# A change to a kernel

A Trainium2 kernel in raw Bass. Each change is traced through the code before it is run; then its result is given, and at the end why.

## The inputs

The reference program's inputs, by name, type and shape:

~~~text
r_bottom_mlp_out: float32 [2048, 128]
ids: int32 [2048, 27]
tbl_0: float32 [1000, 128]
tbl_1: float32 [12500, 128]
tbl_2: float32 [1000, 128]
tbl_3: float32 [1000, 128]
tbl_4: float32 [125000, 128]
tbl_5: float32 [1000, 128]
tbl_6: float32 [1250, 128]
tbl_7: float32 [1250, 128]
tbl_8: float32 [1000, 128]
tbl_9: float32 [1250, 128]
tbl_10: float32 [1000, 128]
tbl_11: float32 [12500, 128]
tbl_12: float32 [1000, 128]
tbl_13: float32 [12500, 128]
tbl_14: float32 [1000, 128]
tbl_15: float32 [1250, 128]
tbl_16: float32 [1250, 128]
tbl_17: float32 [1000, 128]
tbl_18: float32 [1000, 128]
tbl_19: float32 [12500, 128]
tbl_20: float32 [1250, 128]
tbl_21: float32 [1250, 128]
tbl_22: float32 [1250, 128]
tbl_23: float32 [12500, 128]
tbl_24: float32 [1000, 128]
tbl_25: float32 [1250, 128]
tbl_26: float32 [1000, 128]
W_top1: float32 [607, 512]
b_top1: float32 [512]
W_top2: float32 [512, 256]
b_top2: float32 [256]
W_top3: float32 [256, 1]
~~~

## The kernel

This version passes the check below. Lines that stand in the diff are not repeated here, as marked.

~~~python
import concourse.bass as bass
from concourse import mybir
# ... lines 3 to 53 stand in the diff
    ctx = ExitStack()
    with ctx:
        def sb(name, shape, dt):
# ... lines 57 to 86 stand in the diff
        y = sb("y", [1, BLOCK], fp32)
        ps_build = [ctx.enter_context(nc.psum_tensor(f"ps_build{i}", [128, 512], fp32)) for i in range(2)]
        ps_gram = [ctx.enter_context(nc.psum_tensor(f"ps_gram{i}", [128, 1024], fp32)) for i in range(2)]
        ps_dense = [ctx.enter_context(nc.psum_tensor(f"ps_dense{i}", [128, 512], fp32)) for i in range(2)]
# ... lines 91 to 160 stand in the diff
        def _(pool):
            nc.gpsimd.iota(vocab_i[:, :], pattern=[[1, VB]], base=0, channel_multiplier=VB).then_inc(consts_made, 1)
            nc.gpsimd.memset(ident[:, :], 0.0).then_inc(consts_made, 1)
            pool.wait_ge(consts_made, 2)
            nc.gpsimd.affine_select(out=ident[:, :], in_=ident[:, :], compare_op=ALU.not_equal, fill=1.0, base=0,
# ... lines 166 to 332 stand in the diff
                if s >= 2:
                    pe.wait_ge(emb_done, BUILDS * i + s - 1)
                elif not (isinstance(i, int) and i == 0):
                    pe.wait_ge(emb_done, BUILDS * i)
                return ps_build[s % 2]
            def dense_bank(i, w):
                if w >= 2:
# ... lines 340 to 383 stand in the diff
                    last = nc.tensor.transpose(bank[:, k * JG:(k + 1) * JG], bot[:, k, :], ident[:, :])
                last.then_inc(densed, 1)
                pe.wait_ge(gram_dve, GRAMS * (i + 1))
# ... lines 387 to 442 stand in the diff
    from concourse import mybir as _mybir
    from concourse.bass_utils import run_bass_kernel_spmd as _run
    nc = _bacc.Bacc("TRN2", target_bir_lowering=False, num_devices=1)
    tables = [_np.asarray(inputs[f"tbl_{f}"]) for f in range(FEATURES)]
    ids = _np.asarray(inputs["ids"])
    w1 = _np.asarray(inputs["W_top1"])
    gathered, onehot = slots([t.shape[0] for t in tables])
    layouts = {
        "bottom": _np.asarray(inputs["r_bottom_mlp_out"]),
        "ids": ids,
        "ids_onehot": ids[:, onehot].T,
        "w_bottom_a": w1[0:D],
        "w_pairs": w1[pair_rows(gathered + onehot)],
        "w_bottom_b": w1[D + PAIRS:],
        "b1": _np.asarray(inputs["b_top1"]).reshape(H1 // 128, 128).T,
        "w2": _np.asarray(inputs["W_top2"]),
        "b2": _np.asarray(inputs["b_top2"]).reshape(H2 // 128, 128).T,
        "w3": _np.asarray(inputs["W_top3"]).reshape(H2 // 128, 128).T,
    }
    arrays, args = {}, {}
    def operand(name, a):
        a = _np.ascontiguousarray(a)
        arrays[name + "_dram"] = a
        return nc.dram_tensor(name + "_dram", a.shape, _mybir.dt.from_np(a.dtype), kind="ExternalInput").ap()
    for name, a in layouts.items():
        args[name] = operand(name, a)
    args["tables"] = [operand(f"tbl_{f}", t) for f, t in enumerate(tables)]
    args["out"] = nc.dram_tensor("y_dram", (BATCH, 1), _mybir.dt.float32, kind="ExternalOutput").ap()
    dlrm_tower(nc, **args)
    r = _run(nc, [arrays], core_ids=[0])
    return r.results[0]["y_dram"]
~~~

## The check

Each version is built for the chip and then run in the instruction-level simulator with its race detector on. The run must end, and the outputs must be finite and agree with the reference within bounds. A version can fail by a data race, a semaphore race, a deadlock, NaN or inf, wrong values, a read of memory that it has not written, or a refusal by the build. The simulator fills memory that was never written with NaN and refuses most reads of bytes that still belong to an earlier tile.

## Change 1, to the kernel above

~~~diff
--- before.py
+++ after.py
@@ -3,51 +3,70 @@
 from contextlib import ExitStack
 BATCH, FEATURES, D = 2048, 27, 128
 SMALL_VOCAB = 1000
-ONEHOT_TABLES = 7
-BLOCK, TILE = 512, 128
+ONEHOT_TABLES = 8
+BLOCK, HALF, TILE = 512, 256, 128
 BLOCKS, TILES = BATCH // BLOCK, BLOCK // TILE
 PAD = 32
 GROUP = 4
 JG = BLOCK // GROUP
-PAIRS = FEATURES * (FEATURES - 1) // 2
+PG = FEATURES - 1
+PAIRS = FEATURES * PG // 2
 CHUNK = PAIRS // 3
 H1, H2 = 512, 256
+HIGH, LOW = 0, 1
 def slots(vocabs):
     onehot = [f for f in range(FEATURES) if vocabs[f] == SMALL_VOCAB][:ONEHOT_TABLES]
     gathered = [f for f in range(FEATURES) if f not in onehot]
     return gathered, onehot
 def pair_rows(order):
     rows = []
-    for g in range(FEATURES):
+    for g in range(PG):
         for f in range(g + 1, FEATURES):
             a, b = max(order[f], order[g]), min(order[f], order[g])
             rows.append(D + a * (a - 1) // 2 + b)
     return rows
 def dlrm_tower(nc, bottom, ids, ids_onehot, tables, w_bottom_a, w_pairs, w_bottom_b, b1, w2, b2, w3, out):
-    fp32, bf16, i32, i16 = mybir.dt.float32, mybir.dt.bfloat16, mybir.dt.int32, mybir.dt.int16
+    fp32, fp32r, i32 = mybir.dt.float32, mybir.dt.float32r, mybir.dt.int32
     ALU = mybir.AluOpType
     ACT = mybir.ActivationFunctionType
     gathered, onehot = slots([t.shape[0] for t in tables])
     NG, NO = len(gathered), len(onehot)
     VB = 8
     VP = SMALL_VOCAB // VB
+    VP_A = VP // 16 * 16
     FQ = 4
-    TQ = NG // FQ
-    assert NG % FQ == 0 and VP <= 128
-    ID_SLOTS = 2
-    BUILDS = NO + TILES * TQ
+    TQ = (NG + FQ - 1) // FQ
+    OP = NO // 2
+    assert NO % 2 == 0 and VP <= 128
+    def hot_use(half, p):
+        return [("hot", half, p)]
+    def tile_use(t):
+        return [("tile", t, u) for u in range(TQ)]
+    BUILD_ORDER = (hot_use(0, 0) + hot_use(0, 1) + tile_use(0) + hot_use(0, 2) + tile_use(1) + hot_use(0, 3)
+                   + hot_use(1, 0) + hot_use(1, 1) + tile_use(2) + hot_use(1, 2) + hot_use(1, 3) + tile_use(3))
+    BUILDS = len(BUILD_ORDER)
+    assert OP == 4 and BUILDS % 2 == 0
+    def nth(*use):
+        return BUILD_ORDER.index(use)
+    def tile_end(t):
+        return nth("tile", t, TQ - 1) + 1
+    def hot_end(half, p):
+        return nth("hot", half, p) + 1
+    HOTS = 2 * 2 * NO
     GB = 8
     GU = TILE // GROUP // GB
     GRAMS = TILES * GU
-    PG = 4
-    RG = (FEATURES - 1 + PG - 1) // PG
+    GC = GROUP * PG
+    RB = 4
+    RG = (PG + RB - 1) // RB
     M1, M2 = H1 // 128, H2 // 128
     USE_R, USE_G, USE_X = 0, 1, 1 + RG
     USE_1 = USE_X + 3
     USE_2 = USE_1 + M1
     USE_Y = USE_2 + M2
     DENSE = USE_Y + 1
-    reader = (["act"] + ["dve"] * RG + ["act"] * 3 + ["dve", "act"] * (M1 // 2) + ["dve", "act"] * (M2 // 2) + ["act"])
+    reader = ["dve"] + ["dve" if u % 2 == 0 else "act" for u in range(RG)] + ["dve"] * 3 + ["dve"] * M1 + ["act"] * M2 + ["act"]
+    HIGHS = 1 + 3 + M1
     assert DENSE % 2 == 0 and len(reader) == DENSE
     def read_by(engine, upto):
         return reader[:upto].count(engine)
@@ -57,30 +76,35 @@
             return ctx.enter_context(nc.sbuf_tensor(name, shape, dt))
         def sem(name):
             return ctx.enter_context(nc.semaphore(name))
-        embT = sb("embT", [128, BLOCK, PAD], fp32)
-        rows = sb("rows", [128, TILES, NG * D], fp32)
+        KIB = 1024
+        arena_at = (nc.sbuf_base + 31) // 32 * 32
+        arena = sb("arena", [128, 20 * KIB // 4], fp32)
+        def in_arena(name, shape, dt, at):
+            return nc.alloc_sbuf_tensor_at(name, shape, dt, offset=arena_at + at)
+        raw = in_arena("raw", [128, 2, VB * D], fp32, 0)
+        w1p_raw = in_arena("w1p_raw", [CHUNK, 3, H1], fp32, 8 * KIB)
+        w1b_raw = in_arena("w1b_raw", [128, H1], fp32, 14 * KIB)
+        w2_raw = in_arena("w2_raw", [128, M1, H2], fp32, 16 * KIB)
+        gram = in_arena("gram", [128, PG, JG], fp32, 0)
+        h1 = in_arena("h1", [128, 2, M1, BLOCK], fp32r, 0)
+        h2 = in_arena("h2", [128, M2, BLOCK], fp32, 16 * KIB)
+        embT = sb("embT", [128, HALF, PAD], fp32)
+        rows = sb("rows", [128, 2, NG * D], fp32)
         idx = sb("idx", [128, TILES, FEATURES], i32)
-        table = sb("table", [128, NO, 3, VB * D], bf16)
-        id_raw = sb("id_raw", [128, ID_SLOTS, BLOCK], i32)
-        id16 = sb("id16", [128, 2, BLOCK], i16)
-        hot = sb("hot", [128, 2, VB // 2, BLOCK], bf16)
+        table = sb("table", [128, NO, 2, VB * D], fp32r)
+        id_raw = sb("id_raw", [128, 2, 2, HALF], i32)
+        hot = sb("hot", [128, 2, 2, VB // 2, HALF], fp32r)
         vocab_i = sb("vocab_i", [128, VB], i32)
         vocab = sb("vocab", [128, VB], fp32)
         ident = sb("ident", [128, 128], fp32)
-        scratch = sb("scratch", [128, FEATURES * JG], fp32)
-        gram = scratch[:, :].rearrange("p (f j) -> p f j", j=JG)
-        raw = [scratch[0:VP, s * VB * D:(s + 1) * VB * D] for s in range(2)]
-        resid = scratch[0:VP, 2 * VB * D:3 * VB * D]
-        h1 = scratch[:, 0:M1 * BLOCK].rearrange("p (m n) -> p m n", m=M1)
-        h2 = scratch[:, M1 * BLOCK:(M1 + M2) * BLOCK].rearrange("p (m n) -> p m n", m=M2)
         packed = sb("packed", [128, GROUP, PAIRS], fp32)
-        wb = packed[:, 0:2, 0:H1 // 2]
-        pairT = sb("pairT", [CHUNK, 3, BLOCK], fp32)
+        w1b_more = packed[:, 0:2, 0:H1 // 2]
+        pairT = sb("pairT", [CHUNK, 2, 3, BLOCK], fp32r)
         bot = sb("bot", [128, GROUP, D], fp32)
-        botT = sb("botT", [128, BLOCK], fp32)
-        w1p = sb("w1p", [CHUNK, 3, H1], fp32)
-        w1b = sb("w1b", [128, H1], fp32)
-        w2s = sb("w2s", [128, M1, H2], fp32)
+        botT = sb("botT", [128, 2, BLOCK], fp32r)
+        w1p = sb("w1p", [CHUNK, 2, 3, H1], fp32r)
+        w1b = sb("w1b", [128, 2, H1], fp32r)
+        w2s = sb("w2s", [128, 2, M1, H2], fp32r)
         w3s = sb("w3s", [128, M2], fp32)
         b1s = sb("b1s", [128, M1], fp32)
         b2s = sb("b2s", [128, M2], fp32)
@@ -91,70 +115,106 @@
         consts_made = sem("consts_made")
         weights_in = sem("weights_in")
         idx_in = [sem(f"idx_in{t}") for t in range(TILES)]
-        rows_in = [sem(f"rows_in{t}") for t in range(TILES)]
+        rows_in = [sem(f"rows_in{s}") for s in range(2)]
         raw_in = [sem(f"raw_in{s}") for s in range(2)]
-        id_in = [sem(f"id_in{s}") for s in range(ID_SLOTS)]
+        id_in = [sem(f"id_in{s}") for s in range(2)]
         bot_in = sem("bot_in")
-        table_split = sem("table_split")
-        id_cast = sem("id_cast")
+        pad_set = sem("pad_set")
+        table_high = sem("table_high")
+        table_low = sem("table_low")
+        w1b_added = sem("w1b_added")
+        weights_high = sem("weights_high")
+        weights_low = sem("weights_low")
+        loads_begun = sem("loads_begun")
+        gathers_begun = sem("gathers_begun")
         hot_made = sem("hot_made")
         hot_used = sem("hot_used")
-        gathers_begun = sem("gathers_begun")
-        loads_begun = sem("loads_begun")
         built = sem("built")
         emb_done = sem("emb_done")
         grammed = sem("grammed")
         gram_dve = sem("gram_dve")
         gram_act = sem("gram_act")
         densed = sem("densed")
+        relu_done = sem("relu_done")
+        high_made = sem("high_made")
         dense_dve = sem("dense_dve")
         dense_act = sem("dense_act")
-        pad_set = sem("pad_set")
-        w1b_made = sem("w1b_made")
         dve_step = sem("dve_step")
         out_done = sem("out_done")
         dense_read = {"dve": dense_dve, "act": dense_act}
-        id_uses = [len(range(s, NO, ID_SLOTS)) for s in range(ID_SLOTS)]
+        WEIGHT_LOADS = 7
+        def gram_pieces(t, u, k):
+            src = ps_gram[u % 2][PAD * k:PAD * (k + 1), :].rearrange("p (h c) -> p h c", h=2)
+            src = src[:, :, 0:GB // 2 * GC].rearrange("p h (g c) -> p c h g", g=GB // 2)[:, k * PG:(k + 1) * PG]
+            j = (t * GU + u) * GB
+            dst = gram[PAD * k:PAD * (k + 1), :, j:j + GB].rearrange("p f (h g) -> p f h g", h=2)
+            return dst, src
+        def pack_pieces(u):
+            for g in range(u * RB, min((u + 1) * RB, PG)):
+                n = PG - g
+                at = PAIRS - n * (n + 1) // 2
+                src = ps_dense[(USE_G + u) % 2][:, (g % RB) * 128:(g % RB + 1) * 128]
+                yield packed[:, :, at:at + n], src.rearrange("p (k f) -> p k f", k=GROUP)[:, :, g + 1:FEATURES]
         block = ctx.enter_context(nc.Block())
         @block.sync
         def _(sp):
             def load_idx(at, t):
                 sp.dma_start(idx[:, t, :], ids[bass.ds(at, BLOCK), :][t * TILE:(t + 1) * TILE, :]).then_inc(idx_in[t], 16)
-            def load_ids(at, q):
-                src = ids_onehot[q:q + 1, bass.ds(at, BLOCK)].partition_broadcast(128)
-                sp.dma_start(id_raw[:, q % ID_SLOTS, :], src).then_inc(id_in[q % ID_SLOTS], 16)
+            def load_ids(at, n):
+                half, p = n // OP, n % OP
+                src = ids_onehot[2 * p:2 * p + 2, bass.ds(at, BLOCK)][:, half * HALF:(half + 1) * HALF]
+                sp.dma_start(id_raw[:, n % 2, :, :], src.unsqueeze(0).broadcast_to([128, 2, HALF])).then_inc(id_in[n % 2], 16)
             def load_bottom(at):
                 src = bottom[bass.ds(at, BLOCK), :].rearrange("(j k) d -> j k d", k=GROUP)
                 sp.dma_start(bot[:, :, :], src).then_inc(bot_in, 16)
+            def load_table(q):
+                src = tables[onehot[q]].rearrange("(p v) d -> p (v d)", v=VB)
+                sp.dma_start(raw[0:VP_A, q % 2, :], src[0:VP_A, :]).then_inc(raw_in[q % 2], 16)
+                sp.dma_start(raw[VP_A:VP, q % 2, :], src[VP_A:VP, :]).then_inc(raw_in[q % 2], 16)
             def store(i, at):
                 sp.wait_ge(dense_act, read_by("act", DENSE) * (i + 1))
                 sp.sem_inc(loads_begun, 1)
                 sp.dma_start(out[bass.ds(at, BLOCK), :].rearrange("b o -> o b"), y[:, :]).then_inc(out_done, 16)
-            for t in range(TILES):
-                load_idx(0, t)
-            for q in range(NO):
-                if q >= 2:
-                    sp.wait_ge(table_split, q - 1)
-                sp.dma_start(raw[q % 2], tables[onehot[q]].rearrange("(p v) d -> p (v d)", v=VB)).then_inc(raw_in[q % 2], 16)
-                if q >= ID_SLOTS:
-                    sp.wait_ge(id_cast, q - ID_SLOTS + 1)
-                load_ids(0, q)
+            load_idx(0, 0)
+            load_idx(0, 1)
+            load_table(0)
+            load_table(1)
+            load_ids(0, 0)
+            load_ids(0, 1)
+            load_idx(0, 2)
+            load_idx(0, 3)
+            for q in range(2, NO):
+                sp.wait_ge(table_low, q - 1)
+                load_table(q)
             load_bottom(0)
+            for n in range(2, 2 * OP):
+                sp.wait_ge(hot_made, 4 * (n - 1))
+                load_ids(0, n)
             with sp.Fori(1, BLOCKS) as i:
                 at = sp.snap(i * BLOCK)
                 before = sp.snap(i * BLOCK - BLOCK)
-                for t in range(TILES):
-                    sp.wait_ge(rows_in[t], 16 * NG * i)
+                def next_idx(t):
+                    sp.wait_ge(rows_in[t % 2], 16 * NG * (2 * i - 1 + t // 2))
                     sp.sem_inc(loads_begun, 1)
                     load_idx(at, t)
+                def next_ids(n):
+                    sp.wait_ge(hot_made, HOTS * i + 4 * (n - 1))
+                    sp.sem_inc(loads_begun, 1)
+                    load_ids(at, n)
+                next_idx(0)
+                next_idx(1)
+                next_idx(2)
+                next_ids(0)
+                next_ids(1)
+                next_idx(3)
                 sp.wait_ge(densed, DENSE * (i - 1) + USE_R + 1)
                 sp.sem_inc(loads_begun, 1)
                 load_bottom(at)
-                for q in range(NO):
-                    sp.wait_ge(id_cast, NO * i + max(q - ID_SLOTS + 1, 0))
-                    sp.sem_inc(loads_begun, 1)
-                    load_ids(at, q)
+                for n in range(2, OP + 1):
+                    next_ids(n)
                 store(i - 1, before)
+                for n in range(OP + 1, 2 * OP):
+                    next_ids(n)
             store(BLOCKS - 1, BATCH - BLOCK)
             sp.wait_ge(out_done, 16 * BLOCKS)
         @block.gpsimd
@@ -166,167 +226,224 @@
                                     pattern=[[-1, 128]], channel_multiplier=1).then_inc(consts_made, 1)
             def gather(i, t):
                 pool.wait_ge(idx_in[t], 16 * (i + 1))
+                if t >= 2:
+                    pool.wait_ge(built, BUILDS * i + tile_end(t - 2))
+                elif not (isinstance(i, int) and i == 0):
+                    pool.wait_ge(built, BUILDS * (i - 1) + tile_end(t + 2))
                 pool.sem_inc(gathers_begun, 1)
                 for s, f in enumerate(gathered):
                     nc.gpsimd.indirect_dma_start(
-                        rows[:, t, s * D:(s + 1) * D], None, tables[f],
-                        bass.IndirectOffsetOnAxis(idx[:, t, f:f + 1], 0)).then_inc(rows_in[t], 16)
+                        rows[:, t % 2, s * D:(s + 1) * D], None, tables[f],
+                        bass.IndirectOffsetOnAxis(idx[:, t, f:f + 1], 0)).then_inc(rows_in[t % 2], 16)
             for t in range(TILES):
                 gather(0, t)
             with pool.Fori(1, BLOCKS) as i:
                 for t in range(TILES):
-                    pool.wait_ge(built, BUILDS * (i - 1) + NO + TQ * (t + 1))
                     gather(i, t)
         @block.vector
         def _(dve):
-            chain = [0]
-            def link(ins):
-                chain[0] += 1
-                ins.then_inc(dve_step, 1)
-                dve.wait_ge(dve_step, chain[0])
+            def low_part(dst, whole, high):
+                return nc.vector.tensor_tensor(dst, whole, high.bitcast(fp32), ALU.subtract)
             def split_table(q):
-                dve.wait_ge(raw_in[q % 2], 16 * (q // 2 + 1))
-                t = raw[q % 2]
-                link(nc.vector.tensor_copy(table[0:VP, q, 0, :], t))
-                link(nc.vector.tensor_tensor(resid, t, table[0:VP, q, 0, :], ALU.subtract))
-                link(nc.vector.tensor_copy(table[0:VP, q, 1, :], resid))
-                nc.vector.tensor_tensor(table[0:VP, q, 2, :], resid, table[0:VP, q, 1, :],
-                                        ALU.subtract).then_inc(table_split, 1)
-            def make_hot(i, q):
-                s = q % ID_SLOTS
-                dve.wait_ge(id_in[s], 16 * (id_uses[s] * i + q // ID_SLOTS + 1))
-                nc.vector.tensor_copy(id16[:, q % 2, :], id_raw[:, s, :]).then_inc(id_cast, 1)
-                dve.wait_ge(id_cast, NO * i + q + 1)
-                for half in range(2):
-                    first = isinstance(i, int) and q == 0
-                    if half == 0 and not first:
-                        dve.wait_ge(hot_used, NO * i + q)
-                    if half == 1 and q > 0:
-                        dve.wait_ge(built, BUILDS * i + q)
-                    if half == 1 and q == 0 and not first:
-                        dve.wait_ge(built, BUILDS * i - BUILDS + NO)
-                    for v in range(VB // 2):
-                        n = half * VB // 2 + v
-                        last = nc.vector.tensor_scalar(hot[0:VP, half, v, :], id16[0:VP, q % 2, :], vocab[0:VP, n:n + 1],
-                                                       None, ALU.is_equal)
-                    last.then_inc(hot_made, 1)
+                dve.wait_ge(table_high, q + 1)
+                low_part(table[0:VP, q, LOW, :], raw[0:VP, q % 2, :], table[0:VP, q, HIGH, :]).then_inc(table_low, 1)
+            def make_hot(i, half, p):
+                n = half * OP + p
+                first = isinstance(i, int) and i == 0
+                dve.wait_ge(id_in[n % 2], 16 * (OP * i + n // 2 + 1))
+                for q in range(2):
+                    for v0 in range(2):
+                        part = 2 * q + v0
+                        if n > 0 and part < 3:
+                            dve.wait_ge(hot_used, 3 * (2 * OP * i + n - 1) + part + 1)
+                        elif n > 0:
+                            dve.wait_ge(built, BUILDS * i + hot_end((n - 1) // OP, (n - 1) % OP))
+                        elif not first and part < 3:
+                            dve.wait_ge(hot_used, 3 * (2 * OP * i - 1) + part + 1)
+                        elif not first:
+                            dve.wait_ge(built, BUILDS * (i - 1) + hot_end(1, OP - 1))
+                        for v in range(VB // 2):
+                            row = v0 * VB // 2 + v
+                            last = nc.vector.tensor_scalar(hot[0:VP, q, v0, v, :], id_raw[0:VP, n % 2, q, :],
+                                                           vocab[0:VP, row:row + 1], None, ALU.is_equal)
+                        last.then_inc(hot_made, 1)
             def empty_gram(i, t):
                 for u in range(GU):
-                    v = t * GU + u
-                    dve.wait_ge(grammed, GRAMS * i + v + 1)
+                    dve.wait_ge(grammed, GRAMS * i + t * GU + u + 1)
                     for k in (0, 1):
-                        copy_diagonal(nc.vector.tensor_copy, t, u, k, gram_dve)
-            def copy_diagonal(copy, t, u, k, done):
-                src = ps_gram[u % 2][PAD * k:PAD * (k + 1), :].rearrange("p (h c) -> p h c", h=2)
-                src = src[:, :, 0:GB // 2 * GROUP * FEATURES].rearrange("p h (g c) -> p c h g", g=GB // 2)
-                src = src[:, k * FEATURES:(k + 1) * FEATURES]
-                j = (t * GU + u) * GB
-                dst = gram[PAD * k:PAD * (k + 1), :, j:j + GB].rearrange("p f (h g) -> p f h g", h=2)
-                ins = copy(dst, src)
-                if k % 2:
-                    ins.then_inc(done, 1)
-            def dense(i):
+                        last = nc.vector.tensor_copy(*gram_pieces(t, u, k))
+                    last.then_inc(gram_dve, 1)
+            def dense_low(i, w, high_n, dst, high, rows_used=128):
+                dve.wait_ge(high_made, HIGHS * i + high_n + 1)
+                low_part(dst, ps_dense[w % 2][0:rows_used, :], high).then_inc(dense_dve, 1)
+            def relayout(i):
+                dense_low(i, USE_R, 0, botT[:, LOW, :], botT[:, HIGH, :])
                 for u in range(RG):
-                    w = USE_G + u
-                    dve.wait_ge(densed, DENSE * i + w + 1)
-                    for g in range(u * PG, min((u + 1) * PG, FEATURES - 1)):
-                        n = FEATURES - 1 - g
-                        at = PAIRS - n * (n + 1) // 2
-                        src = ps_dense[w % 2][:, (g % PG) * 128:(g % PG + 1) * 128].rearrange("p (k f) -> p k f", k=GROUP)
-                        last = nc.vector.tensor_copy(packed[:, :, at:at + n], src[:, :, g + 1:FEATURES])
-                    last.then_inc(dense_dve, 1)
-                for w in range(USE_1, USE_Y):
-                    if reader[w] != "dve":
-                        continue
-                    m = w - (USE_1 if w < USE_2 else USE_2)
-                    dst, bias = (h1, b1s) if w < USE_2 else (h2, b2s)
-                    dve.wait_ge(densed, DENSE * i + w + 1)
-                    nc.vector.tensor_scalar(dst[:, m, :], ps_dense[w % 2][:, :], bias[:, m:m + 1], 0.0, ALU.add,
-                                            ALU.max).then_inc(dense_dve, 1)
+                    if reader[USE_G + u] == "dve":
+                        dve.wait_ge(densed, DENSE * i + USE_G + u + 1)
+                        for dst, src in pack_pieces(u):
+                            last = nc.vector.tensor_copy(dst, src)
+                        last.then_inc(dense_dve, 1)
+            def pair_lows(i):
+                for c in range(3):
+                    dense_low(i, USE_X + c, 1 + c, pairT[:, LOW, c, :], pairT[:, HIGH, c, :], CHUNK)
+            def layer1_lows(i):
+                for m in range(M1):
+                    dense_low(i, USE_1 + m, 4 + m, h1[:, LOW, m, :], h1[:, HIGH, m, :])
+            def split_weights():
+                dve.wait_ge(weights_in, 16 * WEIGHT_LOADS)
+                halves = w1b_raw[:, :].rearrange("p (a b) -> p a b", a=2)
+                nc.vector.tensor_tensor(halves, halves, w1b_more, ALU.add).then_inc(w1b_added, 1)
+                dve.wait_ge(weights_high, 3)
+                low_part(w1p[:, LOW, :, :], w1p_raw[:, :, :], w1p[:, HIGH, :, :]).then_inc(weights_low, 1)
+                low_part(w1b[:, LOW, :], w1b_raw[:, :], w1b[:, HIGH, :]).then_inc(weights_low, 1)
+                low_part(w2s[:, LOW, :, :], w2_raw[:, :, :], w2s[:, HIGH, :, :]).then_inc(weights_low, 1)
+            def lookups_and_pairs(i, more):
+                make_hot(i, 0, 3)
+                if isinstance(i, int) and i == 0:
+                    split_weights()
+                make_hot(i, 1, 0)
+                empty_gram(i, 0)
+                empty_gram(i, 1)
+                for p in range(1, OP):
+                    make_hot(i, 1, p)
+                if more:
+                    make_hot(i + 1, 0, 0)
+                empty_gram(i, 2)
+                empty_gram(i, 3)
             nc.vector.memset(embT[:, :, FEATURES:PAD], 0.0).then_inc(pad_set, 1)
             dve.wait_ge(consts_made, 1)
-            link(nc.vector.tensor_copy(vocab[:, :], vocab_i[:, :]))
-            for q in range(NO):
-                split_table(q)
-                make_hot(0, q)
-            dve.wait_ge(weights_in, 16 * 8)
-            nc.vector.tensor_tensor(w1b[:, :].rearrange("p (a b) -> p a b", a=2), w1b[:, :].rearrange("p (a b) -> p a b", a=2),
-                                    wb, ALU.add).then_inc(w1b_made, 1)
-            with dve.Fori(0, BLOCKS - 1) as i:
-                for t in range(TILES):
-                    empty_gram(i, t)
-                dense(i)
-                for q in range(NO):
-                    make_hot(i + 1, q)
-            for t in range(TILES):
-                empty_gram(BLOCKS - 1, t)
-            dense(BLOCKS - 1)
+            nc.vector.tensor_copy(vocab[:, :], vocab_i[:, :]).then_inc(dve_step, 1)
+            dve.wait_ge(dve_step, 1)
+            for p in range(OP):
+                split_table(2 * p)
+                split_table(2 * p + 1)
+                if p < OP - 1:
+                    make_hot(0, 0, p)
+            lookups_and_pairs(0, True)
+            def dense_mixed_in(i):
+                relayout(i - 1)
+                make_hot(i, 0, 1)
+                pair_lows(i - 1)
+                make_hot(i, 0, 2)
+                layer1_lows(i - 1)
+            with dve.Fori(1, BLOCKS - 1) as i:
+                dense_mixed_in(i)
+                lookups_and_pairs(i, True)
+            dense_mixed_in(BLOCKS - 1)
+            lookups_and_pairs(BLOCKS - 1, False)
+            relayout(BLOCKS - 1)
+            pair_lows(BLOCKS - 1)
+            layer1_lows(BLOCKS - 1)
         @block.scalar
         def _(act):
-            for dst, src in ((w1b[:, :], w_bottom_a), (wb, w_bottom_b.rearrange("p (a b) -> p a b", a=2)),
-                             (w1p[:, :, :], w_pairs.rearrange("(c p) h -> p c h", c=3)),
-                             (w2s[:, :, :], w2.rearrange("(c p) h -> p c h", p=128)),
+            for dst, src in ((w1b_raw[:, :], w_bottom_a), (w1b_more, w_bottom_b.rearrange("p (a b) -> p a b", a=2)),
+                             (w1p_raw[:, :, :], w_pairs.rearrange("(c p) h -> p c h", c=3)),
+                             (w2_raw[:, :, :], w2.rearrange("(c p) h -> p c h", p=128)),
                              (w3s[:, :], w3), (b1s[:, :], b1), (b2s[:, :], b2)):
                 act.dma_start(dst, src).then_inc(weights_in, 16)
-            act.dma_start(y[:, 0:M2], b2[0:1, :]).then_inc(weights_in, 16)
-            act.wait_ge(weights_in, 16 * 8)
-            def emb_onehot(i):
-                for q in range(NO):
-                    act.wait_ge(built, BUILDS * i + q + 1)
-                    nc.scalar.copy(embT[:, :, NG + q], ps_build[q % 2][:, :]).then_inc(emb_done, 1)
+            def split_table(q):
+                act.wait_ge(raw_in[q % 2], 32 * (q // 2 + 1))
+                nc.scalar.copy(table[0:VP, q, HIGH, :], raw[0:VP, q % 2, :]).then_inc(table_high, 1)
+            def split_weights():
+                act.wait_ge(weights_in, 16 * WEIGHT_LOADS)
+                nc.scalar.copy(w1p[:, HIGH, :, :], w1p_raw[:, :, :]).then_inc(weights_high, 1)
+                nc.scalar.copy(w2s[:, HIGH, :, :], w2_raw[:, :, :]).then_inc(weights_high, 1)
+                act.wait_ge(w1b_added, 1)
+                nc.scalar.copy(w1b[:, HIGH, :], w1b_raw[:, :]).then_inc(weights_high, 1)
+            def emb_hot(i, half, p):
+                s = nth("hot", half, p)
+                act.wait_ge(built, BUILDS * i + s + 1)
+                nc.scalar.copy(embT[:, :, NG + 2 * p:NG + 2 * p + 2],
+                               ps_build[s % 2][:, :].rearrange("p (q b) -> p b q", q=2)).then_inc(emb_done, 1)
             def emb_tile(i, t):
                 for u in range(TQ):
-                    s = NO + t * TQ + u
+                    s = nth("tile", t, u)
+                    n = min(FQ, NG - u * FQ)
                     act.wait_ge(built, BUILDS * i + s + 1)
-                    src = ps_build[s % 2][:, :].rearrange("p (f b) -> p b f", f=FQ)
-                    nc.scalar.copy(embT[:, t * TILE:(t + 1) * TILE, u * FQ:(u + 1) * FQ], src).then_inc(emb_done, 1)
-            def empty_gram(i, t):
-                for u in range(GU):
-                    v = t * GU + u
-                    act.wait_ge(grammed, GRAMS * i + v + 1)
+                    src = ps_build[s % 2][:, 0:n * 128].rearrange("p (f b) -> p b f", f=n)
+                    b = t % 2 * TILE
+                    nc.scalar.copy(embT[:, b:b + TILE, u * FQ:u * FQ + n], src).then_inc(emb_done, 1)
+            def empty_gram(i, t, buffers=range(GU)):
+                for u in buffers:
+                    act.wait_ge(grammed, GRAMS * i + t * GU + u + 1)
                     for k in (2, 3):
-                        copy_diagonal(t, u, k)
-            def copy_diagonal(t, u, k):
-                src = ps_gram[u % 2][PAD * k:PAD * (k + 1), :].rearrange("p (h c) -> p h c", h=2)
-                src = src[:, :, 0:GB // 2 * GROUP * FEATURES].rearrange("p h (g c) -> p c h g", g=GB // 2)
-                src = src[:, k * FEATURES:(k + 1) * FEATURES]
-                j = (t * GU + u) * GB
-                dst = gram[PAD * k:PAD * (k + 1), :, j:j + GB].rearrange("p f (h g) -> p f h g", h=2)
-                ins = nc.scalar.copy(dst, src)
-                if k % 2:
-                    ins.then_inc(gram_act, 1)
-            def dense(i):
-                act.wait_ge(densed, DENSE * i + USE_R + 1)
-                nc.scalar.copy(botT[:, :], ps_dense[USE_R % 2][:, :]).then_inc(dense_act, 1)
+                        last = nc.scalar.copy(*gram_pieces(t, u, k))
+                    last.then_inc(gram_act, 1)
+            def dense_high(i, w, dst, rows_used=128):
+                act.wait_ge(densed, DENSE * i + w + 1)
+                nc.scalar.copy(dst, ps_dense[w % 2][0:rows_used, :]).then_inc(high_made, 1)
+            def relayout(i):
+                dense_high(i, USE_R, botT[:, HIGH, :])
+                for u in range(RG):
+                    if reader[USE_G + u] == "act":
+                        act.wait_ge(densed, DENSE * i + USE_G + u + 1)
+                        for dst, src in pack_pieces(u):
+                            last = nc.scalar.copy(dst, src)
+                        last.then_inc(dense_act, 1)
+            def pair_highs(i):
                 for c in range(3):
-                    w = USE_X + c
+                    dense_high(i, USE_X + c, pairT[:, HIGH, c, :], CHUNK)
+            def layer1(i):
+                for m in range(M1):
+                    w = USE_1 + m
                     act.wait_ge(densed, DENSE * i + w + 1)
-                    nc.scalar.copy(pairT[:, c, :], ps_dense[w % 2][0:CHUNK, :]).then_inc(dense_act, 1)
-                for w in range(USE_1, USE_Y):
-                    if reader[w] != "act":
-                        continue
-                    m = w - (USE_1 if w < USE_2 else USE_2)
-                    dst, bias = (h1, b1s) if w < USE_2 else (h2, b2s)
+                    nc.scalar.activation(ps_dense[w % 2][:, :], ps_dense[w % 2][:, :], ACT.Relu,
+                                         bias=b1s[:, m:m + 1]).then_inc(relu_done, 1)
+                    act.wait_ge(relu_done, M1 * i + m + 1)
+                    nc.scalar.copy(h1[:, HIGH, m, :], ps_dense[w % 2][:, :]).then_inc(high_made, 1)
+            def layer2(i):
+                for m in range(M2):
+                    w = USE_2 + m
                     act.wait_ge(densed, DENSE * i + w + 1)
-                    nc.scalar.activation(dst[:, m, :], ps_dense[w % 2][:, :], ACT.Relu,
-                                         bias=bias[:, m:m + 1]).then_inc(dense_act, 1)
+                    nc.scalar.activation(h2[:, m, :], ps_dense[w % 2][:, :], ACT.Relu,
+                                         bias=b2s[:, m:m + 1]).then_inc(dense_act, 1)
+            def layer3(i):
                 act.wait_ge(densed, DENSE * i + USE_Y + 1)
                 nc.scalar.copy(y[:, :].rearrange("p (j k) -> p k j", k=GROUP),
                                ps_dense[USE_Y % 2][0:1, :].rearrange("p (k j) -> p k j", k=GROUP)).then_inc(dense_act, 1)
-            def tiles(i):
+            def second_half(i):
+                emb_hot(i, 1, 0)
+                emb_hot(i, 1, 1)
+                emb_tile(i, 2)
+                emb_hot(i, 1, 2)
+                emb_hot(i, 1, 3)
+                empty_gram(i, 2, range(GU // 2))
+                emb_tile(i, 3)
+                empty_gram(i, 2, range(GU // 2, GU))
+                empty_gram(i, 3)
+            def block_work(i, dense):
+                if dense:
+                    relayout(i - 1)
+                emb_hot(i, 0, 0)
+                if dense:
+                    pair_highs(i - 1)
+                emb_hot(i, 0, 1)
+                if dense:
+                    layer1(i - 1)
                 emb_tile(i, 0)
-                for t in range(TILES):
-                    if t + 1 < TILES:
-                        emb_tile(i, t + 1)
-                    empty_gram(i, t)
-            emb_onehot(0)
-            with act.Fori(0, BLOCKS - 1) as i:
-                tiles(i)
-                dense(i)
-                emb_onehot(i + 1)
-                act.wait_ge(out_done, 16 * (i + 1))
-            tiles(BLOCKS - 1)
-            dense(BLOCKS - 1)
+                if dense:
+                    layer2(i - 1)
+                emb_hot(i, 0, 2)
+                if dense:
+                    layer3(i - 1)
+                emb_tile(i, 1)
+                emb_hot(i, 0, 3)
+                empty_gram(i, 0)
+                empty_gram(i, 1)
+                second_half(i)
+            for q in range(NO):
+                split_table(q)
+            split_weights()
+            block_work(0, False)
+            with act.Fori(1, BLOCKS) as i:
+                block_work(i, True)
+                act.wait_ge(out_done, 16 * i)
+            relayout(BLOCKS - 1)
+            pair_highs(BLOCKS - 1)
+            layer1(BLOCKS - 1)
+            layer2(BLOCKS - 1)
+            layer3(BLOCKS - 1)
         @block.tensor
         def _(pe):
             def build_bank(i, s):
@@ -340,44 +457,47 @@
                     e = reader[w - 2]
                     pe.wait_ge(dense_read[e], read_by(e, DENSE) * i + read_by(e, w - 1))
                 return ps_dense[w % 2]
-            def onehot_products(i):
-                for q in range(NO):
-                    if isinstance(i, int) and i == 0:
-                        pe.wait_ge(table_split, q + 1)
-                    bank = build_bank(i, q)
-                    n = 0
-                    for half in range(2):
-                        pe.wait_ge(hot_made, 2 * (NO * i + q) + half + 1)
+            def onehot_pair(i, half, p):
+                n = half * OP + p
+                bank = build_bank(i, nth("hot", half, p))
+                for q in range(2):
+                    if isinstance(i, int) and i == 0 and half == 0:
+                        pe.wait_ge(table_low, 2 * p + q + 1)
+                    for v0 in range(2):
+                        part = 2 * q + v0
+                        pe.wait_ge(hot_made, HOTS * i + 4 * n + part + 1)
                         for v in range(VB // 2):
-                            at = (half * VB // 2 + v) * D
-                            for part in range(3):
-                                last = nc.tensor.matmul(bank[:, :], table[0:VP, q, part, at:at + D],
-                                                        hot[0:VP, half, v, :], start=(n == 0), stop=(n == 3 * VB - 1))
-                                n += 1
-                        last.then_inc(built if half else hot_used, 1)
+                            row = (v0 * VB // 2 + v) * D
+                            for half_bits in (HIGH, LOW):
+                                last = nc.tensor.matmul(bank[:, q * HALF:(q + 1) * HALF],
+                                                        table[0:VP, 2 * p + q, half_bits, row:row + D],
+                                                        hot[0:VP, q, v0, v, :], start=(v0 == v == half_bits == 0),
+                                                        stop=(v0 == 1 and v == VB // 2 - 1 and half_bits == LOW))
+                        last.then_inc(hot_used if part < 3 else built, 1)
             def transpose_tile(i, t):
-                pe.wait_ge(rows_in[t], 16 * NG * (i + 1))
+                pe.wait_ge(rows_in[t % 2], 16 * NG * (2 * i + t // 2 + 1))
                 for u in range(TQ):
-                    bank = build_bank(i, NO + t * TQ + u)
-                    for f in range(FQ):
+                    bank = build_bank(i, nth("tile", t, u))
+                    for f in range(min(FQ, NG - u * FQ)):
                         last = nc.tensor.transpose(bank[:, f * 128:(f + 1) * 128],
-                                                   rows[:, t, (u * FQ + f) * D:(u * FQ + f + 1) * D], ident[:, :])
+                                                   rows[:, t % 2, (u * FQ + f) * D:(u * FQ + f + 1) * D], ident[:, :])
                     last.then_inc(built, 1)
-            def pair_products(i, t):
-                pe.wait_ge(emb_done, BUILDS * i + NO + TQ * (t + 1))
-                for u in range(GU):
+            def pair_products(i, t, buffers=range(GU)):
+                ready = [hot_end(0, OP - 1), hot_end(0, OP - 1), hot_end(1, OP - 1), tile_end(3)][t]
+                pe.wait_ge(emb_done, BUILDS * i + ready)
+                for u in buffers:
                     v = t * GU + u
                     if v >= 2:
                         pe.wait_ge(gram_dve, GRAMS * i + v - 1)
                         pe.wait_ge(gram_act, GRAMS * i + v - 1)
                     for g in range(GB):
-                        at = t * TILE + (u * GB + g) * GROUP
-                        four = embT[:, at:at + GROUP, 0:FEATURES]
-                        wide = embT[:, at:at + GROUP, :].rearrange("p k f -> p (k f)")
-                        c = g // (GB // 2) * 512 + g % (GB // 2) * GROUP * FEATURES
-                        last = nc.tensor.matmul(ps_gram[u % 2][:, c:c + GROUP * FEATURES], wide, four, start=True, stop=True)
+                        at = t % 2 * TILE + (u * GB + g) * GROUP
+                        c = g // (GB // 2) * 512 + g % (GB // 2) * GC
+                        last = nc.tensor.matmul(ps_gram[u % 2][:, c:c + GC],
+                                                embT[:, at:at + GROUP, :].rearrange("p k f -> p (k f)"),
+                                                embT[:, at:at + GROUP, 0:PG], start=True, stop=True)
                     last.then_inc(grammed, 1)
-            def dense(i):
+            def relayout(i):
                 pe.wait_ge(bot_in, 16 * (i + 1))
                 bank = dense_bank(i, USE_R)
                 for k in range(GROUP):
@@ -387,56 +507,92 @@
                 pe.wait_ge(gram_act, GRAMS * (i + 1))
                 for u in range(RG):
                     bank = dense_bank(i, USE_G + u)
-                    for g in range(u * PG, min((u + 1) * PG, FEATURES - 1)):
-                        last = nc.tensor.transpose(bank[:, (g % PG) * 128:(g % PG + 1) * 128], gram[:, g, :], ident[:, :])
+                    for g in range(u * RB, min((u + 1) * RB, PG)):
+                        last = nc.tensor.transpose(bank[:, (g % RB) * 128:(g % RB + 1) * 128], gram[:, g, :], ident[:, :])
                     last.then_inc(densed, 1)
-                pe.wait_ge(dense_dve, read_by("dve", DENSE) * i + read_by("dve", USE_X))
+            def wait_dense(i, upto):
+                for e in ("dve", "act"):
+                    pe.wait_ge(dense_read[e], read_by(e, DENSE) * i + read_by(e, upto))
+            def pairs_back(i):
+                wait_dense(i, USE_X)
                 for c in range(3):
                     bank = dense_bank(i, USE_X + c)
                     for k in range(GROUP):
                         last = nc.tensor.transpose(bank[0:CHUNK, k * JG:(k + 1) * JG],
                                                    packed[:, k, c * CHUNK:(c + 1) * CHUNK], ident[:, :])
                     last.then_inc(densed, 1)
-                pe.wait_ge(dense_act, read_by("act", DENSE) * i + read_by("act", USE_1))
+            def split_products(bank, terms):
+                for n, (w, x) in enumerate(terms):
+                    for m, (a, b) in enumerate(((HIGH, HIGH), (HIGH, LOW), (LOW, HIGH))):
+                        last = nc.tensor.matmul(bank[:, :], w(a), x(b), start=(n + m == 0), stop=(n == len(terms) - 1 and m == 2))
+                return last
+            def layer1(i):
                 for m in range(M1):
                     bank = dense_bank(i, USE_1 + m)
                     cols = slice(m * 128, (m + 1) * 128)
-                    nc.tensor.matmul(bank[:, :], w1b[:, cols], botT[:, :], start=True, stop=False)
-                    for c in range(3):
-                        last = nc.tensor.matmul(bank[:, :], w1p[:, c, cols], pairT[:, c, :], start=False, stop=(c == 2))
-                    last.then_inc(densed, 1)
-                for e in ("dve", "act"):
-                    pe.wait_ge(dense_read[e], read_by(e, DENSE) * i + read_by(e, USE_2))
+                    if m == 0:
+                        wait_dense(i, USE_X)
+                    terms = [(lambda a: w1b[:, a, cols], lambda b: botT[:, b, :])]
+                    terms += [(lambda a, c=c: w1p[:, a, c, cols], lambda b, c=c: pairT[:, b, c, :]) for c in range(3)]
+                    if m == 0:
+                        wait_dense(i, USE_1)
+                    split_products(bank, terms).then_inc(densed, 1)
+            def layer2(i):
+                wait_dense(i, USE_2)
                 for m in range(M2):
                     bank = dense_bank(i, USE_2 + m)
-                    for c in range(M1):
-                        last = nc.tensor.matmul(bank[:, :], w2s[:, c, m * 128:(m + 1) * 128], h1[:, c, :],
-                                                start=(c == 0), stop=(c == M1 - 1))
-                    last.then_inc(densed, 1)
-                for e in ("dve", "act"):
-                    pe.wait_ge(dense_read[e], read_by(e, DENSE) * i + read_by(e, USE_Y))
+                    cols = slice(m * 128, (m + 1) * 128)
+                    terms = [(lambda a, c=c: w2s[:, a, c, cols], lambda b, c=c: h1[:, b, c, :]) for c in range(M1)]
+                    split_products(bank, terms).then_inc(densed, 1)
+            def layer3(i):
+                wait_dense(i, USE_Y)
                 bank = dense_bank(i, USE_Y)
                 for c in range(M2):
                     last = nc.tensor.matmul(bank[0:1, :], w3s[:, c:c + 1], h2[:, c, :], start=(c == 0), stop=(c == M2 - 1))
                 last.then_inc(densed, 1)
-            def tiles(i):
+            def second_half(i):
+                onehot_pair(i, 1, 0)
+                onehot_pair(i, 1, 1)
+                transpose_tile(i, 2)
+                onehot_pair(i, 1, 2)
+                onehot_pair(i, 1, 3)
+                pair_products(i, 2, range(GU // 2))
+                transpose_tile(i, 3)
+                pair_products(i, 2, range(GU // 2, GU))
+                pair_products(i, 3)
+            def block_work(i, dense):
+                if dense:
+                    relayout(i - 1)
+                onehot_pair(i, 0, 0)
+                if dense:
+                    pairs_back(i - 1)
+                onehot_pair(i, 0, 1)
+                if dense:
+                    layer1(i - 1)
                 transpose_tile(i, 0)
-                for t in range(TILES):
-                    if t + 1 < TILES:
-                        transpose_tile(i, t + 1)
-                    pair_products(i, t)
+                if dense:
+                    layer2(i - 1)
+                onehot_pair(i, 0, 2)
+                if dense:
+                    layer3(i - 1)
+                transpose_tile(i, 1)
+                onehot_pair(i, 0, 3)
+                if not dense:
+                    pe.wait_ge(pad_set, 1)
+                    pe.wait_ge(weights_low, 3)
+                pair_products(i, 0)
+                pair_products(i, 1)
+                second_half(i)
             pe.wait_ge(consts_made, 3)
-            pe.wait_ge(pad_set, 1)
-            onehot_products(0)
-            pe.wait_ge(weights_in, 16 * 8)
-            pe.wait_ge(w1b_made, 1)
-            with pe.Fori(0, BLOCKS - 1) as i:
-                tiles(i)
-                dense(i)
-                onehot_products(i + 1)
-                pe.wait_ge(dense_act, read_by("act", DENSE) * (i + 1))
-            tiles(BLOCKS - 1)
-            dense(BLOCKS - 1)
+            block_work(0, False)
+            with pe.Fori(1, BLOCKS) as i:
+                block_work(i, True)
+                pe.wait_ge(dense_act, read_by("act", DENSE) * i)
+            relayout(BLOCKS - 1)
+            pairs_back(BLOCKS - 1)
+            layer1(BLOCKS - 1)
+            layer2(BLOCKS - 1)
+            layer3(BLOCKS - 1)
 def kernel(**inputs):
     import numpy as _np
     import concourse.bacc as _bacc
~~~

### Trace

1. The diff in order.
 - Constants: `ONEHOT_TABLES = 8`, `HALF = 256`, `PG = 26`, a `BUILD_ORDER` list, `HOTS`, `GC`, `RB`, a new `reader`, `HIGHS`.
 - Buffers: an `arena` of 20 KiB with aliases `raw`, `w1p_raw`, `w1b_raw`, `w2_raw`, `gram`, `h1`, `h2`. `embT` is halved, `rows` has two slots, and tables, one-hots and weights become fp32r.
 - Semaphores: `table_high`, `table_low`, `weights_high`, `weights_low`, `w1b_added`, `relu_done`, `high_made`; `rows_in` per slot.
 - SP: tables in two DMAs, ids per pair and half. Pool: gathers wait on `built`.
 - DVE: low parts, `make_hot` by pair, `split_weights`, dense work mixed into lookups.
 - ACT: high parts, `split_weights`, `block_work`. PE: the same `block_work` order, three-term products.

2. Space, in bytes per partition: arena 20480, embT 32768, rows 19456, idx 432, table 65536, id_raw 4096, hot 16384, vocab pair 64, ident 512, packed 5616, pairT 12288, bot 2048, botT 4096, w1p 12288, w1b 4096, w2s 8192, w3s/b1s/b2s 32, y 2048. The sum is 210432. The Trainium skill's SBUF page leaves about 208 KiB, so about 2,400 remain before small padding. It fits. PSUM holds 2 + 4 + 2 banks, which is all 8.

3. Counts. NG = 19 and TQ = 5, so BUILDS = 8 + 20 = 28, which is even. `BUILD_ORDER` places hot(0,0) at 0, hot(0,1) at 1, tile 0 at 2..6, hot(0,2) at 7, tile 1 at 8..12, hot(0,3) at 13. PE and ACT run in this order. `reader` has 1 + 7 + 3 + 4 + 2 + 1 = 18 entries, matching DENSE = 18.

4. Do the arena aliases collide? `raw` is 0..8 KiB, `w1p_raw` 8..14, `w1b_raw` 14..16, `w2_raw` 16..20; `gram` is 0..13, `h1` 0..16, `h2` 16..20. The first gram write waits on `grammed`, and PE does `pe.wait_ge(weights_low, 3)` before the first gram matmul. Every raw read precedes the third `weights_low`. For later blocks, `layer2(i - 1)` reads h1 before `pair_products(i, 0)`, and matmuls complete in order. That closes it.

5. Is `embT` overwritten while half 0 is still read? ACT runs `empty_gram(i, 0)` and `empty_gram(i, 1)`, waiting for all `grammed` of tiles 0 and 1, before `emb_hot(i, 1, 0)`. The write of tile 3 goes to columns 128..255 while tile 2 is read from 0..127. Closed.

6. One-hot bank flags: `start=(v0 == v == half_bits == 0)` is true only for the first matmul of each q. The second start clears the bank's bits but not its data, as the Trainium skill's PSUM page says, and the q = 0 group is already finished. No fault there.

7. Table loading on SP. `load_table(q)` waits `table_low` >= q-1. For q = 7 that is 6, given after tables 0..5. DVE splits 0,1, makes hot 0, splits 2,3, makes hot 1, splits 4,5, then wants ids n = 2, which SP sends once table 7 is issued and `hot_made` is 4. Each wait is reachable. Part 0 of hot 2 waits `hot_used` >= 3*1+1 = 4, from PE's pair 1, part 0. PE reaches pair 1 with `build_bank(0, 1)`, which has no wait in block 0. This stretch ends well: tables 6 and 7 are split, so `table_low` = 8.

8. DVE then enters `lookups_and_pairs(0, True)`, whose first line is `make_hot(i, 0, 3)`, with `split_weights()` only after it. For n = 3, part 0: `dve.wait_ge(hot_used, 3 * (2 * OP * i + n - 1) + part + 1)` gives 3*2 + 1 = 7. Pairs 0 and 1 give 3 each, 6 in total. The seventh must come from part 0 of `onehot_pair(0, 0, 2)`.

9. What does PE need to reach that pair? In `block_work(0, False)` the order is `onehot_pair(i, 0, 0)`, `onehot_pair(i, 0, 1)`, `transpose_tile(i, 0)`, `onehot_pair(i, 0, 2)`. The transpose calls `build_bank(0, 2)`, and with s = 2 the line `pe.wait_ge(emb_done, BUILDS * i + s - 1)` waits for 1.

10. Who can raise `emb_done` to 1? Only ACT, in `emb_hot` or `emb_tile`. The first is `emb_hot(0, 0, 0)` inside `block_work(0, False)`. ACT's program order is `split_table` for all eight, `split_weights()`, then `block_work`. So the first `emb_done` is behind ACT's `split_weights`.

11. ACT's `split_weights` passes `weights_in` at 112, from the seven DMAs it issued itself. It copies w1p and w2, then does `act.wait_ge(w1b_added, 1)`. The sole increment of `w1b_added` is on the `tensor_tensor` in DVE's `split_weights`, which stands after `make_hot(0, 0, 3)`.

12. Could another increment open the ring? `hot_used` is incremented only by parts 0..2 of `onehot_pair`, and PE cannot pass its transpose wait. `emb_done` starts at 0 and has no increment outside ACT's two functions. `w1b_added` has one source. The ring is: DVE waits for `hot_used` 7, held by PE; PE waits for `emb_done` 1, held by ACT; ACT waits for `w1b_added` 1, held by DVE. No DMA timing enters it, so every schedule meets it.

13. Remaining places, briefly. Gathers: `rows` slot 0 is refilled for t = 2 only after `tile_end(0)`, which also stalls with PE. `raw_in` at 32*(q//2+1) matches two DMAs per table. Dense low parts wait on `high_made`, with HIGHS = 8 = 1 + 3 + 4. These do not touch the ring.

14. Weighing: space fits, aliases and one-hot buffers are ordered, and no earlier race was found in setup. Whether the fp32r operands and `alloc_sbuf_tensor_at` are accepted is not contradicted by any printed line. The three-engine ring in block 0 is certain, before any output is stored. The forecast is that the run stops with DVE, PE and ACT waiting on each other.

Verdict before the run: it deadlocks (chance of passing: 3 in 100).

### Result

The version deadlocked.

~~~text
DeadlockException: Deadlock detected!
simulate(): machine quiescent with 64 timeline(s) still parked — deadlock:
  core 0 I-1752: parked on SemWait { wait: SyncWait { sync_type: semaphore, id: 116, ant_name: Some("w1b_added"), wait_mode: sem_ge_imm, wait_value: Some(1), wait_reg: None }, receive_overhead_ns: 8 }
  core 0 I-2274: parked on SemWait { wait: SyncWait { sync_type: semaphore, id: 124, ant_name: Some("emb_done"), wait_mode: sem_ge_imm, wait_value: Some(1), wait_reg: None }, receive_overhead_ns: 29 }
[cut]
~~~

## Trying a fix

Steps 8 to 11 found this ring. I-1752, parked on w1b_added 1, is ACT's wait; I-2274, parked on emb_done 1, is PE's; DVE's line is cut. DVE must add w1b before make_hot(i, 0, 3), so split_weights() moves ahead of it.

~~~diff
--- before.py
+++ after.py
@@ -300,7 +300,7 @@
                 low_part(w2s[:, LOW, :, :], w2_raw[:, :, :], w2s[:, HIGH, :, :]).then_inc(weights_low, 1)
             def lookups_and_pairs(i, more):
-                make_hot(i, 0, 3)
                 if isinstance(i, int) and i == 0:
                     split_weights()
+                make_hot(i, 0, 3)
                 make_hot(i, 1, 0)
                 empty_gram(i, 0)
~~~

All eight table splits precede the moved call, so ACT reaches its weight copies without needing hot 3. DVE then adds w1b, ACT finishes weights_high 3, and emb_hot(0, 0, 0) frees PE to raise hot_used to 7. No count or buffer changes. The later block orders of the three engines trace through without a ring. The remaining risk is a race or a numeric fault that the stop in block 0 hid, which is moderate in a change this large. Chance of passing: 85 in 100.

The patched version passed the check.

The run confirms that the moved call ends the ring; the patched version was not run on a chip. It cures the fault, but hot 3 now also waits for `weights_high` 3. "DVE must add w1b before" is too strong: ACT could wait for `w1b_added` later. `emb_hot(0, 0, 0)` alone does not free PE: `build_bank(0, 7)` waits for `emb_done` 6, which takes `emb_hot(0, 0, 1)` and four tile copies more.

## Why change 1 failed

The rule comes from the code: an engine stops at its `wait_ge`, so an increment that stands behind the wait in its program order cannot help to open it.

Before the change ACT waited for `weights_in` only, and went on to `emb_onehot(0)`. DVE's addition raised `w1b_made`, which PE awaited after `onehot_products(0)`, so no engine needed it for the first lookups.

A chip would hang too, as the code's semaphores form the ring; the Trainium skill's page on debugging hangs names unsatisfiable waits as a cause.

The trace in hindsight. The forecast was right. Steps 8 to 12 decided it, and their counts recount correctly. Step 14 left open whether the fp32r operands and `alloc_sbuf_tensor_at` are accepted; the build took them, and the patched version passed with both.

To carry over. When one-time setup is split across two engines by a handshake, compare where each engine's program order places it. Check that neither side, ahead of its own half of the setup, waits on a result that needs block work the other engine has queued behind its wait for that half.
